# A change to a kernel

A Trainium2 kernel in raw Bass. Each change is traced through the code before it is run; then its result is given, and at the end why.

## The inputs

From the reference program:

~~~python
kernel_name = 'mk_metaformer_d1_conv_nhwc256_r2_0e5ce5'
~~~

The reference program's inputs, by name, type and shape:

~~~text
x: float32 [1, 192, 192, 128]
L0_conv_l_pair: float32 [1, 192, 192, 128]
L0_conv_protein_pair: float32 [1, 192, 192, 128]
L0_conv_inter_pair: float32 [1, 192, 192, 128]
L0_conv_z_mask: float32 [1, 192, 192]
L0_conv_ln_g: float32 [128]
L0_conv_ln_b: float32 [128]
L0_conv_lnc_g: float32 [64]
L0_conv_lnc_b: float32 [64]
L0_conv_Wg1: float32 [128, 64]
L0_conv_bg1: float32 [64]
L0_conv_Wg2: float32 [128, 64]
L0_conv_bg2: float32 [64]
L0_conv_Wg3: float32 [128, 64]
L0_conv_bg3: float32 [64]
L0_conv_W1: float32 [128, 64]
L0_conv_b1: float32 [64]
L0_conv_W2: float32 [128, 64]
L0_conv_b2: float32 [64]
L0_conv_W3: float32 [128, 64]
L0_conv_b3: float32 [64]
L0_conv_Wend: float32 [128, 128]
L0_conv_bend: float32 [128]
L0_conv_Wsum: float32 [64, 128]
L0_conv_bsum: float32 [128]
L0_ffn_Wr: float32 [128, 8]
L0_ffn_br: float32 [8]
L0_ffn_W1: float32 [8, 128, 256]
L0_ffn_b1: float32 [8, 256]
L0_ffn_W2: float32 [8, 256, 128]
L0_ffn_b2: float32 [8, 128]
L0_ffn_gamma: float32 [128]
L0_ffn_beta: float32 [128]
~~~

## The kernel

This version passes the check below. Parts that the changes do not touch are left out, as marked.

~~~python
from contextlib import ExitStack
import concourse.bass as bass
from concourse import mybir
F32 = mybir.dt.float32
F32R = mybir.dt.float32r
I32 = mybir.dt.int32
ALU = mybir.AluOpType
ACT = mybir.ActivationFunctionType
AX = mybir.AxisListType
P = 128
N = 192
CH = 128
HID = 64
BLOCK_A = 16
HALF_A = BLOCK_A // 2
NBLK = N // BLOCK_A
LOW = BLOCK_A
HIGH = HALF_A
TPB = LOW + HIGH
NB_HIGH = N - P
CC = 8
# ... lines 22 to 30 left out
CHUNKS = ((0, 8), (8, 16), (16, 24))
CHUNK_DMAS = (1, 1, 2)
def need(eng, sem, value):
    if isinstance(value, int) and value <= 0:
        return
    eng.wait_ge(sem, value)
class Chain:
    def __init__(self, eng, sem):
        self.eng, self.sem, self.count = eng, sem, 0
# ... lines 40 to 43 left out
def load_tiles(eng, dst, src, n, sem, tiles=(0, TPB)):
    lo, hi = tiles
    for t in range(lo, min(hi, LOW), HALF_A):
        eng.dma_start(dst[:, t:t + HALF_A, :],
                      src[bass.ds(BLOCK_A * n + t, HALF_A), 0:P, :].rearrange("a b c -> b a c")).then_inc(sem, 16)
    if hi > LOW:
        for h in range(2):
            eng.dma_start(dst[64 * h:64 * h + 64, LOW:TPB, :],
                          src[bass.ds(BLOCK_A * n + HALF_A * h, HALF_A), P:N, :].rearrange("a b c -> b a c")
                          ).then_inc(sem, 16)
# ... lines 54 to 56 left out
RSQRT_STEPS = 9
LN_STEPS = 5 + RSQRT_STEPS + 1
def rsqrt_step(v, step, y, t, var):
    if step == 0:
        return v.tensor_scalar(y.bitcast(I32), var.bitcast(I32), -0.5, float(RSQRT_MAGIC), ALU.mult, ALU.add)
    part = (step - 1) % 4
# ... lines 63 to 66 left out
    if part == 2:
        return v.scalar_tensor_tensor(t, t, -1.25 / 0.375 ** 0.5, t, ALU.add, ALU.mult)
    return v.scalar_tensor_tensor(y, t, 1.875, y, ALU.add, ALU.mult)
def ln_step(nc, dve, step, stepped, before, stats, work, channels, mulv, addv, rstd, shift, plus=0.0):
    v = nc.vector
    mean2, m2, diff, sq, var, t = (work[:, k, :] for k in range(6))
    y = rstd
    if step > 0:
        dve.wait_ge(stepped, before + step)
    if step == 0:
        ins = v.tensor_tensor(work[:, 0:2, :].rearrange("p k w -> p w k"), stats[:, :, 1:3], stats[:, :, 4:6], ALU.add)
    elif step == 1:
        ins = v.tensor_tensor(diff, stats[:, :, 1], stats[:, :, 4], ALU.subtract)
    elif step == 2:
        ins = v.scalar_tensor_tensor(sq, diff, 0.25 * mulv, diff, ALU.mult, ALU.mult)
    elif step == 3:
        ins = v.scalar_tensor_tensor(var, m2, mulv / channels, sq, ALU.mult, ALU.add)
    elif step == 4:
        ins = v.tensor_scalar(var, var, addv, None, ALU.add)
    elif step < 5 + RSQRT_STEPS:
        ins = rsqrt_step(v, step - 5, y, t, var)
# ... lines 88 to 114 stand in the diff
        ins = rsqrt_step(v, step - 5, y, t, var)
    else:
        ins = v.scalar_tensor_tensor(shift, mean2, -0.5, y, ALU.mult, ALU.mult)
    ins.then_inc(stepped, 1)
def setup_parts(nc, d, s, ctx, ps):
    sb = lambda name, shape, dt=F32: ctx.enter_context(nc.sbuf_tensor(name, shape, dt))
    sem = lambda name: ctx.enter_context(nc.semaphore(name))
    zm_low = sb("zm_low", [P, N])
# ... lines 123 to 126 left out
    foldc = sb("foldc", [HID, P])
# ... lines 128 to 154 left out
    def gpsimd(pool):
        for dst, src in more_loads:
            pool.dma_start(dst, src).then_inc(more_loaded, 16)
        nc.gpsimd.memset(s["ident"][:], 0.0).then_inc(ident_made, 1)
# ... lines 159 to 161 left out
        nc.gpsimd.memset(s["ones"][:], 1.0).then_inc(const_made, 1)
        nc.gpsimd.memset(zeros[:], 0.0).then_inc(const_made, 1)
        nc.gpsimd.memset(s["ws2"][:], 0.0).then_inc(const_made, 1)
    def vector_first(dve):
# ... lines 166 to 172 left out
        v.tensor_scalar(fold[:], zeros[:], ln_b[:, 0:1], 1.0 / CH, ALU.add, ALU.mult).then_inc(folds_made, 1)
        v.tensor_scalar(foldc[:], zeros[0:HID, :], lnc_b[0:HID, 0:1], 1.0 / HID, ALU.add, ALU.mult).then_inc(folds_made, 1)
        chain.link(v.tensor_scalar(bias_row[:, 0:512], bias_row[:, 0:512], 1.0 / CH, None, ALU.mult))
        v.tensor_scalar(bias_row[:, 512:640], bias_row[:, 512:640], 1.0 / HID, None, ALU.mult).then_inc(folds_made, 1)
# ... lines 177 to 183 left out
            v.scalar_tensor_tensor(s["ws2"][half, CH * h:CH * h + CH], ws_raw[half, :], lnc_g[half, 0:1],
                                   ps[half, 1, 0:CH], ALU.mult, ALU.add)
# ... lines 186 to 192 left out
    def tensor(pe):
# ... lines 194 to 196 left out
        ident = s["ident"]
        for bank, cols in ((2, slice(0, P)), (3, slice(P, N)), (4, slice(64, N))):
# ... lines 199 to 203 left out
        nc.tensor.matmul(ps[:, 0, :], s["ones"][0:1, :], bias_row[:, 0:512], start=False, stop=True).then_inc(folded, 1)
        nc.tensor.matmul(ps[:, 1, 0:CH], foldc[:], ws_raw[0:HID, :], start=True, stop=False)
        nc.tensor.matmul(ps[:, 1, 0:CH], s["ones"][0:1, :], bias_row[:, 512:640], start=False, stop=True).then_inc(folded, 1)
# ... lines 207 to 209 left out
for _s, (_name, _k, _size) in enumerate(PASSES):
# ... lines 211 to 215 left out
STATS_A = [[] for _ in range(NG_A)]
COEFS_A = [[] for _ in range(NG_A)]
# ... lines 218 to 223 left out
IP_TAIL = TPB - IP_SPLIT
EARLY, LATE = 0, 1
EARLY_TILES, LATE_TILES = 2 * TPB + IP_SPLIT, IP_TAIL + TPB
# ... lines 227 to 234 left out
FIRST_STATS = [[] for _ in range(NG_A)]
# ... lines 236 to 245 left out
def chain_step(nc, dve, step, stepped, before, stats, work, parts, rstd, shift, ready):
    v = nc.vector
    tiles = stats.shape[1]
    mean2, m2, diff, sq, var, t = (work[:, q, 0:tiles] for q in range(6))
# ... lines 250 to 253 left out
        ins = v.tensor_tensor(work[:, 0:2, 0:tiles].rearrange("p q w -> p w q"), stats[:, :, 1:3], stats[:, :, 4:6], ALU.add)
    elif step == 1:
        ins = v.tensor_tensor(diff, stats[:, :, 1], stats[:, :, 4], ALU.subtract)
    elif step == 2:
        ins = v.scalar_tensor_tensor(sq, diff, 0.25, diff, ALU.mult, ALU.mult)
    elif step == 3:
        ins = v.scalar_tensor_tensor(var, m2, 1.0 / CH, sq, ALU.mult, ALU.add)
    elif step == 4:
        for lo, hi, factor, addend in parts:
            ins = v.tensor_scalar(var[:, lo:hi], var[:, lo:hi], factor, addend, ALU.mult, ALU.add)
    elif step < 5 + RSQRT_STEPS:
        ins = rsqrt_step(v, step - 5, y, t, var)
    elif step == LN_STEPS - 1:
        ins = v.scalar_tensor_tensor(shift, mean2, -0.5, y, ALU.mult, ALU.mult)
# ... lines 268 to 278 left out
def operand_loads(bufs, d, name, g, a_lo, a_hi):
    lo, hi = CC * a_lo, CC * a_hi
    view = lambda name, rows, g: d[name][rows, bass.ds(g, 1), lo:hi].rearrange("b o c -> b (o c)")
    to = lambda rows=slice(0, P), shift=0: bufs[name][rows, lo + shift:hi + shift]
    low, high, first, second = slice(0, P), slice(P, N), slice(0, 64), slice(64, P)
# ... lines 284 to 292 left out
def project_phase(nc, d, s):
    with ExitStack() as ctx:
        sb = lambda name, shape, dt=F32: ctx.enter_context(nc.sbuf_tensor(name, shape, dt))
        sem = lambda name: ctx.enter_context(nc.semaphore(name))
# ... lines 297 to 299 left out
        work = sb("work_a", [P, 6, EARLY_TILES])
# ... lines 301 to 309 left out
        psT = ctx.enter_context(nc.psum_tensor("psT_a", [P, 2, 512], F32))
        psZ = ctx.enter_context(nc.psum_tensor("psZ_a", [P, 3, 2, 512], F32))
# ... lines 312 to 316 left out
        turned, copied, projected = sem("turned"), sem("copied"), sem("projected")
        gated, masked, multiplied = sem("gated"), sem("masked"), sem("multiplied")
        stored = [sem("stored_ab"), sem("stored_pp"), sem("stored_lp")]
# ... lines 320 to 322 left out
        block = ctx.enter_context(nc.Block())
# ... lines 324 to 409 left out
            def op(x, r, b):
                return nc.scalar.activation(x, x, ACT.Identity, bias=b, scale=r)
            def copy_turned(n, count, grp):
                i, g, t0, size = grp
                act.wait_ge(turned, NG_A * n + count + 1)
                need(act, projected, NG_A * n + count - 1)
                if i == 0:
                    for k, (lo, _) in enumerate(CHUNKS):
                        if t0 == lo:
                            need(act, stored_xT[k], 16 * (n + count // NG_A))
                nc.scalar.copy(turned_x(count, i, t0, size), psT[:, count % 2, 0:size * P]).then_inc(copied, 1)
# ... lines 421 to 442 left out
            def op(x, r, b):
                return nc.gpsimd.tensor_scalar(x, x, r, b, ALU.mult, ALU.add)
            def wait(sem, value):
                wait_by_event(pool, sem, value, pool_passed)
# ... lines 447 to 451 left out
                nc.gpsimd.tensor_tensor(by_group(s["tri"][:, TPB * n + 4 * g:TPB * n + 4 * g + 4, :]),
                                        by_group(ip_prod[:, g % 4, :].rearrange("p (t c) -> p t c", t=4)),
                                        ab3, ALU.mult).then_inc(q_made, 1)
# ... lines 455 to 479 left out
            def turn(n, count, grp):
                i, g, t0, size = grp
                pe.wait_ge(normed_act, NG_A * n + count + 1)
                pe.wait_ge(normed_pool, NG_A * n + count + 1)
                need(pe, copied, NG_A * n + count - 1)
                for j in range(size):
                    ins = nc.tensor.transpose(psT[:, count % 2, j * P:j * P + P], tiles_in[i][:, t0 + j, :], s["ident"][:])
                ins.then_inc(turned, 1)
# ... lines 488 to 502 left out
        def _(dve):
# ... lines 504 to 513 left out
            def coef_step(n, chain, step):
                nonlocal chains
                if step == 0:
                    dve.wait_ge(statted[chain], n + 1)
                if chain == EARLY:
                    lo, hi, parts = 0, EARLY_TILES, [(0, EARLY_TILES, 1.0, EPS5)]
                else:
                    lo, hi = IP_TAIL if n == 0 else 0, IP_TAIL if n == NBLK else LATE_TILES
                    ends = ((0, IP_TAIL, 1.0, EPS5), (IP_TAIL, LATE_TILES, 1.0 + EPS5, EPS5 * EPS6))
                    parts = [(a - lo, b - lo, factor, addend) for a, b, factor, addend in ends if lo <= a and b <= hi]
                now = chain_coefs[chain][:, :, lo:hi]
                chain_step(nc, dve, step, own, LN_STEPS * chains, chain_stats[chain][:, lo:hi], work, parts, now[:, 0], now[:, 1],
                           coefs_ready[chain])
                chains += step == CHAIN_STEPS - 1
            def body(n, last):
                for G, (i, g, t0, size) in enumerate(GROUPS_A):
                    coefs, tiles = COEFS_A[G], STATS_A[G]
                    if n == 0:
                        tiles = FIRST_STATS[G] + [(i_, ahead_by, t_) for i_, ahead_by, t_ in tiles
# ... lines 533 to 552 left out
                    gate = sig[:, G % 2, :]
                    if i == 0:
                        z = psZ[:, G % 3, :, :]
                        gate = gate[:, 0:size * 3 * HID].rearrange("p (t c) -> p t c", t=size)
                        v.tensor_tensor(out, z[:, :, 0:3 * HID].rearrange("p t (g c) -> p t g c", c=CC),
                                        gate.rearrange("p t (g c) -> p t g c", c=CC), ALU.mult).then_inc(multiplied, 1)
                    else:
                        z = psZ[:, G % 3, 0, :].rearrange("p (t c) -> p t c", t=size)[:, :, 0:HID]
                        gate = gate[:, 0:size * HID].rearrange("p (t c) -> p t c", t=size)
# ... lines 562 to 580 left out
def load_turned(eng, d, s, n, k):
    lo, hi = CHUNKS[k]
    eng.dma_start(mix_buffers(s)[1][:, n % 2, lo:hi, :].rearrange("p t c -> p (t c)"),
                  d["s_xT"][bass.ds(n, 1), :, lo * P:hi * P].rearrange("o p c -> (o p) c")).then_inc(s["loaded_xT"][n % 2][k], 16)
# ... lines 585 to 589 left out
def triangle_phase(nc, d, s):
    with ExitStack() as ctx:
        sb = lambda name, shape, dt=F32: ctx.enter_context(nc.sbuf_tensor(name, shape, dt))
        sem = lambda name: ctx.enter_context(nc.semaphore(name))
# ... lines 594 to 602 left out
        psT = ctx.enter_context(nc.psum_tensor("psT_b", [P, 2, 2, 512], F32))
        psO = ctx.enter_context(nc.psum_tensor("psO_b", [P, 4, 512], F32))
        loaded = s["operands_loaded"]
        turned, copied, summed, taken = sem("turned_b"), sem("copied_b"), sem("summed_b"), sem("taken_b")
        packed_act, packed_pool, packed_dve = sem("packed_act"), sem("packed_pool"), sem("packed_dve")
        block = ctx.enter_context(nc.Block())
        PAIRS_B = NCG * PAIR
        def place(Q):
            g, q = divmod(Q, PAIR)
            return g, g % 2, q
# ... lines 613 to 617 left out
        def pair_of(operand, Q, rows=slice(0, P)):
# ... lines 619 to 621 left out
        def _(sp):
# ... lines 623 to 636 left out
        def _(pe):
            ident = s["ident"]
            def turn(Q):
                g, par, q = place(Q)
                if q == 0:
                    pe.wait_ge(loaded[par], 16 * N_LOADS * (g // 2 + 2 - par))
                need(pe, copied, Q - 1)
                wide, high = psT[:, Q % 2, 0, 0:2 * N], psT[:, Q % 2, 1, 0:2 * N]
                ends = lambda ap: ap.rearrange("p (e j) -> p e j", e=2)[:, :, P:N]
                for half, a in ((wide, 0), (high, P)):
                    for e in range(2):
                        nc.tensor.transpose(half[:, N * e:N * e + P], row(par, "ab1_low", a, 2 * q + e), ident[:])
                    ins = nc.tensor.transpose(ends(half), row(par, "ab1_high", a, 2 * q), ident[:])
                ins.then_inc(turned, 1)
            turn(0)
            for C in range(HID):
                Q, e = divmod(C, 2)
                if e == 0:
                    pe.wait_ge(copied, Q + 1)
                    pe.wait_ge(packed_act, Q + 1)
                    pe.wait_ge(packed_pool, Q + 1)
                    pe.wait_ge(packed_dve, Q + 1)
                need(pe, taken, 2 * (C - 3))
                out = psO[:, C % 4, :]
                steps = [(sta[:, Q % 2, e, :], mov[:, Q % 2, e, :]) for sta, mov in ((ab1T, pp_now), (lp_now, ab2_now), (sta_now, mov_now))]
                for k, (sta, mov) in enumerate(steps):
                    nc.tensor.matmul(out[:, 0:N], sta[:, 0:P], mov, start=(k == 0), stop=(k == 2))
                for k, (sta, mov) in enumerate(steps):
                    for h in range(2):
                        part = mov.rearrange("p (n u) -> p n u", u=LOW)[:, :, HIGH * h:HIGH * h + HIGH]
# ... lines 667 to 672 left out
        def _(act):
            for Q in range(PAIRS_B):
                may_pack(act, Q)
                nc.scalar.copy(pp_now[:, Q % 2], pair_of(pp_low, Q)).then_inc(packed_act, 1)
                act.wait_ge(turned, Q + 1)
                nc.scalar.copy(ab1T[:, Q % 2].rearrange("p e j -> p (e j)"), psT[:, Q % 2, 0, 0:2 * N])
                nc.scalar.copy(sta_now[0:64, Q % 2].rearrange("p e j -> p (e j)"), psT[0:64, Q % 2, 1, 0:2 * N]).then_inc(copied, 1)
        @block.gpsimd
        def _(pool):
            for Q in range(PAIRS_B):
                may_pack(pool, Q)
                nc.gpsimd.tensor_copy(lp_now[:, Q % 2], pair_of(lp_low, Q))
                nc.gpsimd.tensor_copy(mov_now[:, Q % 2], pair_of(mov_high, Q)).then_inc(packed_pool, 1)
        @block.vector
        def _(dve):
            tri = s["tri"][:].rearrange("p (n u) c -> p n u c", u=TPB)
            def pack(Q):
                may_pack(dve, Q)
                nc.vector.tensor_copy(ab2_now[:, Q % 2], pair_of(ab2_low, Q))
                nc.vector.tensor_copy(sta_now[64:P, Q % 2], pair_of(sta_high, Q, slice(64, P))).then_inc(packed_dve, 1)
            def add(tiles, part):
                nc.vector.tensor_tensor(tiles, part, tiles, ALU.add).then_inc(taken, 1)
            pack(0)
            for C in range(HID):
                if C % 2 == 0 and C // 2 + 1 < PAIRS_B:
                    pack(C // 2 + 1)
                dve.wait_ge(summed, C + 1)
# ... lines 700 to 943 stand in the diff
                  d["s_x2"][bass.ds(n, 1), :, lo * CH:hi * CH].rearrange("o p c -> (o p) c")).then_inc(s["x2_loaded"][k], 16)
def norm_x2(nc, s, n, g, i):
    t = 4 * g + i
    r, b = (s["coef_2"][:, q, bass.ds(TPB * n + t, 1)] for q in range(2))
    ins = nc.vector.tensor_scalar(s["xh_d"][:, g % 2, i, :], s["x2"][:, t, :], r, b, ALU.mult, ALU.add)
    if i == 3:
        ins.then_inc(s["normed_d"], 1)
def route_phase(nc, d, s):
    with ExitStack() as ctx:
        sb = lambda name, shape, dt=F32: ctx.enter_context(nc.sbuf_tensor(name, shape, dt))
        sem = lambda name: ctx.enter_context(nc.semaphore(name))
        E = EXPERTS
# ... lines 956 to 960 left out
        sq = sb("router_squares", [1, 3, E, E])
# ... lines 962 to 970 left out
        summed_shift, mean_made, turned, mean_kept, logits = (
# ... lines 972 to 976 left out
        block = ctx.enter_context(nc.Block())
# ... lines 978 to 980 left out
        def _(pool):
# ... lines 982 to 986 left out
        def _(sp):
# ... lines 988 to 991 left out
            for k in ("gamma", "beta"):
                sp.dma_start(s[k][:], d[k].rearrange("(o c) -> o c", o=1).broadcast_to([P, CH])).then_inc(affine_loaded, 16)
# ... lines 994 to 1005 left out
        def _(pe):
            ones = s["ones"]
# ... lines 1008 to 1010 left out
            nc.tensor.matmul(ps[:, 0, 0:1], mean[:], ones[:, 0:1], start=False, stop=True).then_inc(turned, 1)
# ... lines 1012 to 1014 left out
            nc.tensor.matmul(ps[0:1, 1, 0:E], ones[0:1, 0:1], br[:], start=False, stop=True).then_inc(logits, 1)
            pe.wait_ge(weights_made, 1)
            nc.tensor.matmul(ps[:, 2, 0:2], ones[0:1, :], w_pair[:], start=True, stop=True).then_inc(weights_spread, 1)
            pe.wait_ge(experts_loaded, 8 * 16)
            nc.tensor.transpose(ps[:, 0, 0:NCHUNK], b1_rows[:], s["ident"][0:NCHUNK, 0:NCHUNK]).then_inc(b1_turned, 1)
            pe.wait_ge(b2_made, 1)
            nc.tensor.matmul(ps[:, 3, 0:CH], ones[0:1, :], b2_row[:], start=True, stop=True).then_inc(b2_spread, 1)
        @block.scalar
        def _(act):
            act.wait_ge(max_made, 1)
            nc.scalar.activation(vec[:, 0], ps[0:1, 1, 0:E], ACT.Exp, bias=scal[:, 0:1], accum_out=scal[:, 1:2]).then_inc(own_a, 1)
            act.wait_ge(probs_ready, 1)
            nc.scalar.activation(vec[:, 3], vec[:, 2], ACT.Exp, bias=scal[:, 3:4], accum_out=scal[:, 4:5]).then_inc(own_a, 1)
            act.wait_ge(gap_made, 1)
            nc.scalar.activation(scal[:, 6:7], scal[:, 5:6], ACT.Exp).then_inc(own_a, 1)
        @block.vector
        def _(dve):
            chain = Chain(dve, own)
# ... lines 1033 to 1039 stand in the diff
            dve.wait_ge(logits, 1)
            L(v.reduce_max(scal[:, 2:3], ps[0:1, 1, 0:E], AX.X))
            v.tensor_scalar(scal[:, 0:1], scal[:, 2:3], -1.0, None, ALU.mult).then_inc(max_made, 1)
            dve.wait_ge(own_a, 1)
            L(v.reciprocal(scal[:, 7:8], scal[:, 1:2]))
            L(v.tensor_scalar(vec[:, 1], vec[:, 0], scal[:, 7:8], None, ALU.mult))
            L(v.tensor_scalar(vec[:, 2], vec[:, 1], CAPACITY / TOKENS, None, ALU.min))
            L(v.reduce_max(scal[:, 2:3], vec[:, 2], AX.X))
            v.tensor_scalar(scal[:, 3:4], scal[:, 2:3], -1.0, None, ALU.mult).then_inc(probs_ready, 1)
            by_f = vec[:, 2].unsqueeze(1).broadcast_to([1, E, E])
            by_e = vec[:, 2].unsqueeze(2).broadcast_to([1, E, E])
            dve.wait_ge(below_made, 2)
            v.tensor_tensor(sq[:, 0], by_f, by_e, ALU.is_gt)
            L(v.tensor_tensor(sq[:, 1], by_f, by_e, ALU.is_equal))
            L(v.tensor_tensor(sq[:, 1], sq[:, 1], below, ALU.mult))
            L(v.tensor_tensor(sq[:, 0], sq[:, 0], sq[:, 1], ALU.add))
            v.reduce_sum(vec[:, 4], sq[:, 0], AX.X)
# ... lines 1057 to 1081 left out
            v.scalar_tensor_tensor(b2_row[:], b2_raw[:, 0, :], w_col[0:1, 0:1], b2_raw[:, 1, :], ALU.mult, ALU.add).then_inc(b2_made, 1)
# ... lines 1083 to 1093 left out
CHAINS_D = [(GROUPS_D * n + lo, GROUPS_D * n + hi) for n in range(NBLK)
# ... lines 1095 to 1098 left out
for _c, (_first, _end) in enumerate(CHAINS_D):
    for _step in range(LN_STEPS):
# ... lines 1101 to 1115 left out
def ffn_phase(nc, d, s):
    with ExitStack() as ctx:
        sb = lambda name, shape, dt=F32: ctx.enter_context(nc.sbuf_tensor(name, shape, dt))
        sem = lambda name: ctx.enter_context(nc.semaphore(name))
        G4 = 4 * CH
        x2 = s["x2"]
# ... lines 1122 to 1125 left out
        stats, work, coef = sb("stats_d", [P, TPB, 6]), sb("work_d", [P, 6, TPB]), sb("coef_d", [P, 2, 2, TPB])
        psT = ctx.enter_context(nc.psum_tensor("psT_d", [P, 2, 512], F32))
        psH = ctx.enter_context(nc.psum_tensor("psH_d", [P, NCHUNK, 512], F32))
        psY = ctx.enter_context(nc.psum_tensor("psY_d", [P, 2, 512], F32))
        loaded, stored = s["x2_loaded"], [sem(f"stored_out_{i}") for i in range(len(CHUNKS))]
        normed = s["normed_d"]
        turned, copied, raised, gelued, lowered = (sem(f"{k}_d") for k in ("turned", "copied", "raised", "gelued", "lowered"))
# ... lines 1133 to 1135 left out
        statted, stepped = sem("statted_d"), sem("coef_stepped_d")
        block = ctx.enter_context(nc.Block())
        NG = GROUPS_D
        def place(G):
            return G // NG, G // NG % 2, G % NG
# ... lines 1141 to 1143 left out
        def _(sp):
            def store(G):
                n, par, g = place(G)
                k = g // 2
                lo, hi = CHUNKS[k]
# ... lines 1149 to 1175 left out
        def _(act):
            def op(out, x, r, b):
                return nc.scalar.activation(out, x, ACT.Identity, bias=b, scale=r)
            def copy_turned(G):
                act.wait_ge(turned, G + 1)
                need(act, raised, NCHUNK * (G - 1))
                nc.scalar.copy(xT_high[:, G % 2, :], psT[:, G % 2, :]).then_inc(copied, 1)
# ... lines 1183 to 1197 left out
        def _(pe):
            def turn(G):
                pe.wait_ge(normed, G + 1)
                need(pe, split, G - 1)
                for i in range(4):
                    ins = nc.tensor.transpose(psT[:, G % 2, i * P:i * P + P], xh[:, G % 2, i, :], s["ident"][:])
                ins.then_inc(turned, 1)
# ... lines 1205 to 1229 left out
            def op(out, x, r, b):
                return nc.gpsimd.tensor_scalar(out, x, r, b, ALU.mult, ALU.add)
# ... lines 1232 to 1284 left out
            def coef_step(c, step):
                first, end = CHAINS_D[c]
                n, par, g = place(first)
                tiles = slice(4 * g, 4 * (g + end - first))
                if step == 0:
                    dve.wait_ge(statted, end)
                    need(dve, stepped, LN_STEPS * c)
                    need(dve, scaled, NG * (n - 1))
                ln_step(nc, dve, step, stepped, LN_STEPS * c, stats[:, tiles], work[:, :, tiles], CH, 1.0, EPS5,
                        coef[:, par, 0, tiles], coef[:, par, 1, tiles])
# ... lines 1295 to 1363 left out
        chunk_sems = lambda name: [ctx.enter_context(nc.semaphore(f"{name}_{k}")) for k in range(len(CHUNKS))]
        s["loaded_x"] = [chunk_sems(f"loaded_xc{par}") for par in range(2)]
        s["loaded_xT"] = [chunk_sems(f"loaded_xT{par}") for par in range(2)]
# ... lines 1367 to 1370 left out
        with nc.sbuf_tensor("tri", [P, NBLK * TPB, HID], F32) as tri:
# ... lines 1372 to 1374 left out
            with nc.psum_tensor("psR", [P, 512], F32) as psR:
# ... lines 1376 to 1398 left out
~~~

## The check

Each version is built for the chip and then run in the instruction-level simulator with its race detector on. The run must end, and the outputs must be finite and agree with the reference within bounds. A version can fail by a data race, a semaphore race, a deadlock, NaN or inf, wrong values, a read of memory that it has not written, or a refusal by the build. The simulator fills memory that was never written with NaN and refuses most reads of bytes that still belong to an earlier tile.

## Change 1, to the kernel above

~~~diff
--- before.py
+++ after.py
@@ -88,27 +88,24 @@
     else:
         ins = v.scalar_tensor_tensor(shift, mean2, -0.5, y, ALU.mult, ALU.mult)
     ins.then_inc(stepped, 1)
-KINDS_C = 2
-TRI_KIND, X2_KIND = 0, 1
-def ln_pair_step(nc, dve, step, stepped, before, stats, work, channels, coefs):
+def ln_mix_step(nc, dve, step, stepped, before, stats, work, channels, coefs):
     v = nc.vector
-    kinds = [k for k in range(KINDS_C) if channels[k]]
-    lo, hi = kinds[0], kinds[-1] + 1
-    part = lambda ap: ap[:, lo:hi, :].rearrange("p k w -> p (k w)")
-    mean2, m2, diff, sq, var, t = (part(work[:, q]) for q in range(6))
-    y, shift = part(coefs[:, 0]), part(coefs[:, 1])
-    of = stats[:, lo:hi].rearrange("p k w s -> p (k w) s")
+    lo, hi = channels[0][0], channels[-1][1]
+    mean2, m2, diff, sq, var, t = (work[:, q, lo:hi] for q in range(6))
+    y, shift = coefs[:, 0, lo:hi], coefs[:, 1, lo:hi]
+    of = stats[:, lo:hi]
     if step > 0:
         dve.wait_ge(stepped, before + step)
     if step == 0:
-        ins = v.tensor_tensor(work[:, 0:2, lo:hi, :].rearrange("p q k w -> p (k w) q"), of[:, :, 1:3], of[:, :, 4:6], ALU.add)
+        ins = v.tensor_tensor(work[:, 0:2, lo:hi].rearrange("p q w -> p w q"), of[:, :, 1:3], of[:, :, 4:6], ALU.add)
     elif step == 1:
         ins = v.tensor_tensor(diff, of[:, :, 1], of[:, :, 4], ALU.subtract)
     elif step == 2:
         ins = v.scalar_tensor_tensor(sq, diff, 0.25, diff, ALU.mult, ALU.mult)
     elif step == 3:
-        for k in kinds:
-            ins = v.scalar_tensor_tensor(work[:, 4, k, :], work[:, 1, k, :], 1.0 / channels[k], work[:, 3, k, :], ALU.mult, ALU.add)
+        for first, end, width in channels:
+            ins = v.scalar_tensor_tensor(work[:, 4, first:end], work[:, 1, first:end], 1.0 / width, work[:, 3, first:end],
+                                         ALU.mult, ALU.add)
     elif step == 4:
         ins = v.tensor_scalar(var, var, EPS5, None, ALU.add)
     elif step < 5 + RSQRT_STEPS:
@@ -700,244 +697,245 @@
                 src = psO[:, C % 4, :]
                 add(tri[:, :, 0:LOW, C], src[:, 0:N].rearrange("p (n u) -> p n u", u=LOW))
                 add(tri[:, :, LOW:TPB, C], src[:, N:N + N // 2].rearrange("p (n u) -> p n u", u=HIGH))
-PAIRS = TPB // 2
 CHUNK_OF = [k for k, (lo, hi) in enumerate(CHUNKS) for _ in range(lo, hi)]
+QUADS = TPB // 4
+SLOTS_C = QUADS * NBLK
+X2_RING = 3
+TRI_GROUPS = ((0, 6), (6, 12), (12, 21), (21, 33), (33, 45), (45, 57), (57, 72))
+X2_GROUPS = ((0, 12), (12, 24), (24, 36), (36, 48), (48, 60), (60, 66), (66, 72))
+CHAINS_C = [(TRI_GROUPS[0], None), (TRI_GROUPS[1], None), (TRI_GROUPS[2], None), (TRI_GROUPS[3], X2_GROUPS[0]),
+            (TRI_GROUPS[4], X2_GROUPS[1]), (TRI_GROUPS[5], X2_GROUPS[2]), (TRI_GROUPS[6], X2_GROUPS[3]),
+            (None, X2_GROUPS[4]), (None, X2_GROUPS[5]), (None, X2_GROUPS[6])]
+TRI_COLS = 4 * max(hi - lo for lo, hi in TRI_GROUPS)
+X2_COLS = 4 * max(hi - lo for lo, hi in X2_GROUPS)
+TRI_CHAIN = {q: c for c, (tri, _) in enumerate(CHAINS_C) if tri for q in range(*tri)}
+X2_CHAIN = {q: c for c, (_, x2) in enumerate(CHAINS_C) if x2 for q in range(*x2)}
+MEASURED = [[] for _ in range(SLOTS_C)]
+for _c, _from, _to in ((1, 0, 2), (2, 2, 8), (3, 8, 13), (4, 13, 25), (5, 25, 37), (6, 37, 49)):
+    _tiles = range(4 * CHAINS_C[_c][0][0], 4 * CHAINS_C[_c][0][1])
+    for _k, _t in enumerate(_tiles):
+        MEASURED[_from + _k * (_to - _from) // len(_tiles)].append(_t)
+CHAIN_STEPS_C = LN_STEPS + 1
+CHAIN_SLOTS = {1: (2, 2), 2: (8, 2), 3: (13, 3), 4: (25, 3), 5: (37, 3), 6: (49, 3), 7: (61, 3), 8: (67, 3), 9: (73, 1)}
+STEPS_C = {}
+for _c, (_from, _n) in CHAIN_SLOTS.items():
+    for _step in range(CHAIN_STEPS_C):
+        STEPS_C.setdefault(_from + _step * _n // CHAIN_STEPS_C, []).append((_c, _step))
+ROUTED_IN = {}
+for _lo, _hi, _from, _per in ((0, 12, 17, 1), (12, 24, 29, 1), (24, 36, 41, 1), (36, 48, 53, 1), (48, 60, 65, 2), (60, 66, 71, 3),
+                              (66, 72, 73, 6)):
+    for _q in range(_lo, _hi):
+        ROUTED_IN.setdefault(_from + (_q - _lo) // _per, []).append(_q)
+LAST_C = 73
 def mix_phase(nc, d, s):
     with ExitStack() as ctx:
         sb = lambda name, shape, dt=F32: ctx.enter_context(nc.sbuf_tensor(name, shape, dt))
         sem = lambda name: ctx.enter_context(nc.semaphore(name))
         x_in, xT_in = mix_buffers(s)
-        x2 = sb("x2_c", [P, 2, TPB, CH])
-        coefs = sb("coefs_c", [P, 2, 2, KINDS_C, TPB])
-        coef_t, coef_2 = coefs[:, :, :, TRI_KIND, :], coefs[:, :, :, X2_KIND, :]
-        tri_n = sb("tri_n", [P, 4, 2, HID])
-        triT, gate, y = sb("triT_c", [P, 2, P]), sb("end_gate", [P, 2, 2, CH]), sb("y_c", [P, 2, 2, CH])
-        stats = sb("stats_c", [P, 2, KINDS_C, TPB, 6])
-        stats_t, stats_x = stats[:, :, TRI_KIND], stats[:, :, X2_KIND]
-        work = sb("work_c", [P, 6, KINDS_C, TPB])
+        x2 = sb("x2_c", [P, X2_RING, TPB, CH])
+        coefs = sb("coefs_c", [P, 2, TRI_COLS + X2_COLS])
+        coef_t = sb("coef_t", [P, 2, NBLK * TPB])
+        coef_2 = s["coef_2"]
+        tri_n = sb("tri_n", [P, 3, 4, HID])
+        triT, gate, y = sb("triT_c", [P, 2, 2 * P]), sb("end_gate", [P, 2, 4, CH]), sb("y_c", [P, 2, 4, CH])
+        stats = sb("stats_c", [P, 2, TRI_COLS + X2_COLS, 6])
+        work = sb("work_c", [P, 6, TRI_COLS + X2_COLS])
         psT = ctx.enter_context(nc.psum_tensor("psT_c", [P, 2, 512], F32))
         psZ = ctx.enter_context(nc.psum_tensor("psZ_c", [P, 2, 512], F32))
         psW = ctx.enter_context(nc.psum_tensor("psW_c", [P, 2, 512], F32))
-        chunk_sems = lambda name: [sem(f"{name}_{k}") for k in range(len(CHUNKS))]
         loaded_x = s["loaded_x"]
-        stored = [chunk_sems(f"stored_x2{par}") for par in range(2)]
-        tri_normed_pool, turned, copied, projected, gated, tri_projected = (
-            sem(k) for k in ("tri_normed_pool", "turned_c", "copied_c", "projected_c", "gated_c", "tri_projected"))
-        tri_normed_act = sem("tri_normed_act")
+        stored = [[sem(f"stored_x2_{ring}_{k}") for k in range(len(CHUNKS))] for ring in range(X2_RING)]
+        tri_normed_pool, tri_normed_act, turned, copied, projected, gated, tri_projected = (
+            sem(k) for k in ("tri_normed_pool", "tri_normed_act", "turned_c", "copied_c", "projected_c", "gated_c", "tri_projected"))
         statted_t, statted_x, pool_passed = sem("statted_t"), sem("statted_x"), sem("pool_passed_c")
-        stepped, shifted_t, coefst_ready, coefs2_ready = (
-            sem(k) for k in ("coefs_stepped_c", "shifted_t", "coefst_ready", "coefs2_ready"))
+        stepped, coefst_ready, coefs2_ready = (sem(k) for k in ("coefs_stepped_c", "coefst_ready", "coefs2_ready"))
         y_made, x2_made, routed = sem("y_made"), sem("x2_made"), s["routed"]
         block = ctx.enter_context(nc.Block())
-        ROUTE_FROM = 10
-        def all_pairs(slot, tail=0):
-            for m in range(NBLK // 2):
-                for par in range(2):
-                    for j in range(PAIRS):
-                        slot(m, par, j)
-            for j in range(tail):
-                slot(NBLK // 2, j // PAIRS, j % PAIRS)
-        def there(m, par):
-            return not isinstance(m, int) or 0 <= 2 * m + par < NBLK
-        def after(m, par, j, k):
-            if j + k >= PAIRS:
-                m, par, j = (m, 1, j - PAIRS) if par == 0 else (m + 1, 0, j - PAIRS)
-            return (m, par, j + k) if there(m, par) else None
-        def next_block(m, par):
-            return (m, 1) if par == 0 else (m + 1, 0)
-        def last_block(m, par):
-            return (m, 0) if par == 1 else (m - 1, 1)
-        def to_measure(m, par, j):
-            if isinstance(m, int) and (m, par) == (0, 0):
-                block = (0, 1) if j < PAIRS // 2 else (1, 0)
-                return [block + (2 * j % PAIRS + i,) for i in range(2)]
-            return [(m + 1, par, j)] if there(m + 1, par) else []
+        def place(Q):
+            return Q // QUADS, Q % QUADS
+        def tri_chains(c):
+            return sum(tri is not None for tri, _ in CHAINS_C[:c + 1])
+        def x2_chains(c):
+            return sum(x2_group is not None for _, x2_group in CHAINS_C[:c + 1])
         @block.sync
         def _(sp):
-            def slot(m, par, j):
-                n = 2 * m + par
-                for k, (lo, hi) in enumerate(CHUNKS):
-                    if j == hi // 2 - 1:
-                        if there(m + 1, par):
-                            sp.wait_ge(projected, PAIRS * n + hi // 2)
-                            load_turned(sp, d, s, n + 2, k)
-                        sp.wait_ge(x2_made, PAIRS * n + hi // 2)
-                        sp.dma_start(d["s_x2"][bass.ds(n, 1), :, lo * CH:hi * CH].rearrange("o p c -> (o p) c"),
-                                     x2[:, par, lo:hi, :].rearrange("p t c -> p (t c)")).then_inc(stored[par][k], 16)
-                        if there(m + 1, par):
-                            load_tiles(sp, x_in[:, par], d["x"], n + 2, loaded_x[par][k], (lo, hi))
-            all_pairs(slot)
-            for par in range(2):
+            for Q in range(SLOTS_C):
+                n, q = place(Q)
+                if q % 2 == 0:
+                    continue
+                k = q // 2
+                lo, hi = CHUNKS[k]
+                if n + 2 < NBLK:
+                    sp.wait_ge(projected, Q + 1)
+                    load_turned(sp, d, s, n + 2, k)
+                sp.wait_ge(x2_made, Q + 1)
+                sp.dma_start(d["s_x2"][bass.ds(n, 1), :, lo * CH:hi * CH].rearrange("o p c -> (o p) c"),
+                             x2[:, n % X2_RING, lo:hi, :].rearrange("p t c -> p (t c)")).then_inc(stored[n % X2_RING][k], 16)
+                if n + 2 < NBLK:
+                    load_tiles(sp, x_in[:, n % 2], d["x"], n + 2, loaded_x[n % 2][k], (lo, hi))
+            for ring in range(X2_RING):
                 for k in range(len(CHUNKS)):
-                    sp.wait_ge(stored[par][k], 16 * NBLK // 2)
-        def norm_tri(wait, op, sem_out, m, par, j, which):
-            n, t = 2 * m + par, 2 * j + which
-            if j == 0:
-                wait(coefst_ready, n + 1)
-            if not isinstance(m, int) or PAIRS * n + j > 3:
-                wait(turned, PAIRS * n + j - 3)
-            op(tri_n[:, j % 4, which, :], s["tri"][:, bass.ds(TPB * n + t, 1), :].rearrange("p o c -> p (o c)"),
-               coef_t[:, par, 0, t:t + 1], coef_t[:, par, 1, t:t + 1]).then_inc(sem_out, 1)
+                    sp.wait_ge(stored[ring][k], 16 * NBLK // X2_RING)
+        def norm_tri(wait, op, sem_out, Q, tiles):
+            c = TRI_CHAIN[Q]
+            if Q == CHAINS_C[c][0][0]:
+                wait(coefst_ready, 2 * tri_chains(c))
+            if Q > 2:
+                wait(turned, Q - 2)
+            for i in tiles:
+                t = 4 * Q + i
+                ins = op(tri_n[:, Q % 3, i, :], s["tri"][:, t, :], coef_t[:, 0, t:t + 1], coef_t[:, 1, t:t + 1])
+            ins.then_inc(sem_out, 1)
         @block.scalar
         def _(act):
             def op(out, x, r, b):
                 return nc.scalar.activation(out, x, ACT.Identity, bias=b, scale=r)
-            def copy_turned(m, par, j):
-                c = PAIRS * (2 * m + par) + j
-                act.wait_ge(turned, c + 1)
-                need(act, tri_projected, c - 1)
-                nc.scalar.copy(triT[:, j % 2, :], psT[:, j % 2, 0:P]).then_inc(copied, 1)
-            def slot(m, par, j):
-                c = PAIRS * (2 * m + par) + j
-                three, one = after(m, par, j, 3), after(m, par, j, 1)
-                if three:
-                    norm_tri(act.wait_ge, op, tri_normed_act, *three, 0)
-                if one:
-                    copy_turned(*one)
-                act.wait_ge(projected, c + 1)
-                need(act, y_made, c - 1)
-                nc.scalar.activation(gate[:, j % 2], psZ[:, j % 2, 0:2 * CH].rearrange("p (t c) -> p t c", t=2),
+            def copy_turned(Q):
+                act.wait_ge(turned, Q + 1)
+                need(act, tri_projected, Q - 1)
+                nc.scalar.copy(triT[:, Q % 2, :], psT[:, Q % 2, 0:2 * P]).then_inc(copied, 1)
+            for Q in range(2):
+                norm_tri(act.wait_ge, op, tri_normed_act, Q, (0, 2))
+            copy_turned(0)
+            for Q in range(SLOTS_C):
+                if Q + 2 < SLOTS_C:
+                    norm_tri(act.wait_ge, op, tri_normed_act, Q + 2, (0, 2))
+                if Q + 1 < SLOTS_C:
+                    copy_turned(Q + 1)
+                act.wait_ge(projected, Q + 1)
+                need(act, y_made, Q - 1)
+                nc.scalar.activation(gate[:, Q % 2], psZ[:, Q % 2, :].rearrange("p (t c) -> p t c", t=4),
                                      ACT.Sigmoid).then_inc(gated, 1)
-            for j in range(3):
-                norm_tri(act.wait_ge, op, tri_normed_act, 0, 0, j, 0)
-            copy_turned(0, 0, 0)
-            all_pairs(slot)
         @block.gpsimd
         def _(pool):
             def op(out, x, r, b):
                 return nc.gpsimd.tensor_scalar(out, x, r, b, ALU.mult, ALU.add)
             def wait(sem, value):
                 wait_by_event(pool, sem, value, pool_passed)
-            def slot(m, par, j):
-                n = 2 * m + par
-                three = after(m, par, j, 3)
-                if three:
-                    norm_tri(wait, op, tri_normed_pool, *three, 1)
-                k = CHUNK_OF[2 * j]
-                pool.wait_ge(y_made, PAIRS * n + j + 1)
-                if 2 * j == CHUNKS[k][0]:
-                    need(pool, stored[par][k], 16 * m)
-                    pool.wait_ge(loaded_x[par][k], 16 * CHUNK_DMAS[k] * (m + 1))
-                if not isinstance(m, int) or m > 0:
-                    pool.wait_ge(routed, PAIRS * (n - 2) + j + 1)
-                nc.gpsimd.tensor_tensor(x2[:, par, 2 * j:2 * j + 2, :], y[:, j % 2], x_in[:, par, 2 * j:2 * j + 2, :],
+            for Q in range(2):
+                norm_tri(wait, op, tri_normed_pool, Q, (1, 3))
+            for Q in range(SLOTS_C):
+                n, q = place(Q)
+                if Q + 2 < SLOTS_C:
+                    norm_tri(wait, op, tri_normed_pool, Q + 2, (1, 3))
+                k = q // 2
+                pool.wait_ge(y_made, Q + 1)
+                if q % 2 == 0:
+                    need(pool, stored[n % X2_RING][k], 16 * (n // X2_RING))
+                    pool.wait_ge(loaded_x[n % 2][k], 16 * CHUNK_DMAS[k] * (n // 2 + 1))
+                need(pool, routed, Q - X2_RING * QUADS + 1)
+                tiles = slice(4 * q, 4 * q + 4)
+                nc.gpsimd.tensor_tensor(x2[:, n % X2_RING, tiles, :], y[:, Q % 2], x_in[:, n % 2, tiles, :],
                                         ALU.add).then_inc(x2_made, 1)
-            for j in range(3):
-                norm_tri(wait, op, tri_normed_pool, 0, 0, j, 1)
-            all_pairs(slot)
         @block.tensor
         def _(pe):
             w_end = s["w_all"][:, 6 * HID:6 * HID + CH]
-            def turn(m, par, j):
-                c = PAIRS * (2 * m + par) + j
-                need(pe, copied, c - 1)
-                pe.wait_ge(tri_normed_act, c + 1)
-                pe.wait_ge(tri_normed_pool, c + 1)
-                nc.tensor.transpose(psT[:, j % 2, 0:P], tri_n[:, j % 4].rearrange("p t c -> p (t c)"), s["ident"][:]
-                                    ).then_inc(turned, 1)
-            def slot(m, par, j):
-                n = 2 * m + par
-                c = PAIRS * n + j
-                if there(m, par):
-                    one = after(m, par, j, 1)
-                    if one:
-                        turn(*one)
-                    k = CHUNK_OF[2 * j]
-                    if 2 * j == CHUNKS[k][0]:
-                        pe.wait_ge(s["loaded_xT"][par][k], 16 * (m + 1))
-                    need(pe, gated, c - 1)
-                    for i in range(2):
-                        ins = nc.tensor.matmul(psZ[:, j % 2, CH * i:CH * i + CH], xT_in[:, par, 2 * j + i, :], w_end,
+            def turn(Q):
+                need(pe, copied, Q - 1)
+                pe.wait_ge(tri_normed_act, Q + 1)
+                pe.wait_ge(tri_normed_pool, Q + 1)
+                for h in range(2):
+                    ins = nc.tensor.transpose(psT[:, Q % 2, P * h:P * h + P],
+                                              tri_n[:, Q % 3, 2 * h:2 * h + 2].rearrange("p t c -> p (t c)"), s["ident"][:])
+                ins.then_inc(turned, 1)
+            def route(Q):
+                n, q = place(Q)
+                c = X2_CHAIN[Q]
+                if Q == CHAINS_C[c][1][0]:
+                    pe.wait_ge(coefs2_ready, x2_chains(c))
+                for k in range(4):
+                    t = 4 * Q + k
+                    ins = nc.tensor.matmul(s["psR"][32 * k:32 * k + 1, 0:CH], coef_2[:, 0, t:t + 1], x2[:, n % X2_RING, 4 * q + k, :],
+                                           start=False, stop=(Q == SLOTS_C - 1))
+                ins.then_inc(routed, 1)
+            nc.tensor.matmul(s["psR"][:, 0:CH], s["ones"][0:HID, :], s["ws2"][0:HID, CH:2 * CH], start=True, stop=False)
+            turn(0)
+            for Q in range(LAST_C + 1):
+                if Q + 1 < SLOTS_C:
+                    turn(Q + 1)
+                if Q < SLOTS_C:
+                    n, q = place(Q)
+                    if q % 2 == 0:
+                        pe.wait_ge(s["loaded_xT"][n % 2][q // 2], 16 * (n // 2 + 1))
+                    need(pe, gated, Q - 1)
+                    for i in range(4):
+                        ins = nc.tensor.matmul(psZ[:, Q % 2, CH * i:CH * i + CH], xT_in[:, n % 2, 4 * q + i, :], w_end,
                                                start=True, stop=True)
                     ins.then_inc(projected, 1)
-                    pe.wait_ge(copied, c + 1)
-                    need(pe, y_made, c - 1)
-                    nc.tensor.matmul(psW[:, j % 2, 0:2 * CH], triT[:, j % 2, :], s["ws2"][:], start=True, stop=True
-                                     ).then_inc(tri_projected, 1)
-                if j >= ROUTE_FROM:
-                    (rm, rpar), pair = last_block(m, par), j - ROUTE_FROM
-                else:
-                    (rm, rpar), pair = (m - 1, par), j + PAIRS - ROUTE_FROM
-                if there(rm, rpar):
-                    if pair == 0:
-                        pe.wait_ge(coefs2_ready, 2 * rm + rpar + 1)
-                    if pair % 2 == 1:
-                        ends = isinstance(rm, int) and 2 * rm + rpar == NBLK - 1 and pair == PAIRS - 1
-                        for k in range(4):
-                            t = 2 * pair - 2 + k
-                            ins = nc.tensor.matmul(s["psR"][32 * k:32 * k + 1, 0:CH], coef_2[:, rpar, 0, t:t + 1], x2[:, rpar, t, :],
-                                                   start=False, stop=ends)
-                        ins.then_inc(routed, 2)
-            nc.tensor.matmul(s["psR"][:, 0:CH], s["ones"][0:HID, :], s["ws2"][0:HID, CH:2 * CH], start=True, stop=False)
-            turn(0, 0, 0)
-            all_pairs(slot, PAIRS + ROUTE_FROM)
+                    pe.wait_ge(copied, Q + 1)
+                    need(pe, y_made, Q - 1)
+                    for h in range(2):
+                        ins = nc.tensor.matmul(psW[:, Q % 2, 2 * CH * h:2 * CH * h + 2 * CH], triT[:, Q % 2, P * h:P * h + P], s["ws2"][:],
+                                               start=True, stop=True)
+                    ins.then_inc(tri_projected, 1)
+                for R in ROUTED_IN.get(Q, []):
+                    route(R)
         @block.vector
         def _(dve):
             v = nc.vector
-            chain_steps = LN_STEPS + 2
-            def stats_tri(m, par, j):
-                n = 2 * m + par
-                for t in (2 * j, 2 * j + 1):
-                    ins = v.bn_stats(stats_t[:, par, t, :], s["tri"][:, bass.ds(TPB * n + t, 1), :].rearrange("p o c -> p (o c)"))
-                if j == PAIRS - 1:
+            def stats_tri(t):
+                c = TRI_CHAIN[t // 4]
+                lo, hi = (4 * edge for edge in CHAINS_C[c][0])
+                ins = v.bn_stats(stats[:, c % 2, TRI_COLS - hi + t, :], s["tri"][:, t, :])
+                if t == hi - 1:
                     ins.then_inc(statted_t, 1)
-            def coef_step(m, par, step):
-                n = 2 * m + par
-                before = LN_STEPS * n
-                tri_there, x2_there = there(m, par), there(m - 1, par)
-                now = coefs[:, par]
+            def stats_x2(Q, i):
+                n, q = place(Q)
+                c = X2_CHAIN[Q]
+                lo, hi = CHAINS_C[c][1]
+                if i == 0:
+                    dve.wait_ge(x2_made, Q + 1)
+                ins = v.bn_stats(stats[:, c % 2, TRI_COLS + 4 * (Q - lo) + i, :], x2[:, n % X2_RING, 4 * q + i, :])
+                if Q == hi - 1 and i == 3:
+                    ins.then_inc(statted_x, 1)
+            def coef_step(c, step):
+                tri, x2_group = CHAINS_C[c]
+                before = LN_STEPS * c
+                channels = []
+                if tri:
+                    lo, hi = (4 * edge for edge in tri)
+                    channels.append((TRI_COLS - (hi - lo), TRI_COLS, HID))
+                if x2_group:
+                    lo2, hi2 = (4 * edge for edge in x2_group)
+                    channels.append((TRI_COLS, TRI_COLS + hi2 - lo2, CH))
+                if step == 0:
+                    if tri:
+                        dve.wait_ge(statted_t, tri_chains(c))
+                    if x2_group:
+                        dve.wait_ge(statted_x, x2_chains(c))
                 if step < LN_STEPS:
-                    if step == 0:
-                        if tri_there:
-                            dve.wait_ge(statted_t, n + 1)
-                        if x2_there:
-                            dve.wait_ge(statted_x, n - 1)
-                            need(dve, routed, PAIRS * (n - 3) + 2)
-                    ln_pair_step(nc, dve, step, stepped, before, stats[:, par], work, (HID if tri_there else 0, CH if x2_there else 0), now)
-                elif step == LN_STEPS:
-                    dve.wait_ge(stepped, before + LN_STEPS)
-                    if tri_there:
-                        v.tensor_scalar(now[:, 1, TRI_KIND, :], now[:, 1, TRI_KIND, :], 1.0, None, ALU.add).then_inc(shifted_t, 1)
-                    if x2_there:
-                        v.tensor_copy(s["coef_2"][:, :, bass.ds(TPB * (n - 2), TPB)], coef_2[:, par]).then_inc(coefs2_ready, 1)
-                elif tri_there:
-                    dve.wait_ge(shifted_t, n + 1)
-                    zm = s["mask"][:, bass.ds(TPB * n, TPB)].unsqueeze(1).broadcast_to([P, 2, TPB])
-                    v.tensor_tensor(coef_t[:, par], coef_t[:, par], zm, ALU.mult).then_inc(coefst_ready, 1)
-            def stats_x2(m, par, j):
-                n = 2 * m + par
-                dve.wait_ge(x2_made, PAIRS * n + j + 1)
-                for t in (2 * j, 2 * j + 1):
-                    ins = v.bn_stats(stats_x[:, par, t, :], x2[:, par, t, :])
-                if j == PAIRS - 1:
-                    ins.then_inc(statted_x, 1)
-            def slot(m, par, j):
-                n = 2 * m + par
-                now, ahead, behind = there(m, par), there(*next_block(m, par)), there(*last_block(m, par))
-                first, per = (6, 7) if isinstance(m, int) and (m, par) == (0, 0) else (1, 3)
-                for part in range(max(per, 4)):
-                    if (ahead or behind) and j >= first and part < per and per * (j - first) + part < chain_steps:
-                        coef_step(*next_block(m, par), per * (j - first) + part)
-                    if part == 1 and now:
-                        c = PAIRS * n + j
-                        dve.wait_ge(tri_projected, c + 1)
-                        dve.wait_ge(gated, c + 1)
-                        need(dve, x2_made, c - 1)
-                        v.tensor_tensor(y[:, j % 2], psW[:, j % 2, 0:2 * CH].rearrange("p (t c) -> p t c", t=2),
-                                        gate[:, j % 2], ALU.mult).then_inc(y_made, 1)
-                    if part == 2:
-                        if j > 0 and now:
-                            stats_x2(m, par, j - 1)
-                        if j == 0 and behind:
-                            stats_x2(*last_block(m, par), PAIRS - 1)
-                    if part == 3:
-                        for pair in to_measure(m, par, j):
-                            stats_tri(*pair)
-            for j in range(PAIRS):
-                stats_tri(0, 0, j)
-            for step in range(chain_steps):
-                coef_step(0, 0, step)
-            all_pairs(slot, ROUTE_FROM)
+                    ln_mix_step(nc, dve, step, stepped, before, stats[:, c % 2], work, channels, coefs)
+                    return
+                dve.wait_ge(stepped, before + LN_STEPS)
+                if tri:
+                    cols, zm = slice(TRI_COLS - (hi - lo), TRI_COLS), s["mask"][:, lo:hi]
+                    v.tensor_tensor(coef_t[:, 0, lo:hi], coefs[:, 0, cols], zm, ALU.mult).then_inc(coefst_ready, 1)
+                    v.scalar_tensor_tensor(coef_t[:, 1, lo:hi], coefs[:, 1, cols], 1.0, zm, ALU.add, ALU.mult).then_inc(coefst_ready, 1)
+                if x2_group:
+                    v.tensor_copy(coef_2[:, :, lo2:hi2], coefs[:, :, TRI_COLS:TRI_COLS + hi2 - lo2]).then_inc(coefs2_ready, 1)
+            def make_y(Q):
+                dve.wait_ge(tri_projected, Q + 1)
+                dve.wait_ge(gated, Q + 1)
+                need(dve, x2_made, Q - 1)
+                v.tensor_tensor(y[:, Q % 2], psW[:, Q % 2, :].rearrange("p (t c) -> p t c", t=4), gate[:, Q % 2],
+                                ALU.mult).then_inc(y_made, 1)
+            for t in range(4 * TRI_GROUPS[0][1]):
+                stats_tri(t)
+            for step in range(CHAIN_STEPS_C):
+                coef_step(0, step)
+            for Q in range(LAST_C + 1):
+                steps = STEPS_C.get(Q, [])
+                measured = MEASURED[Q] if Q < SLOTS_C else []
+                for part in range(max(5, len(steps))):
+                    if part < len(steps):
+                        coef_step(*steps[part])
+                    if part == 0 and Q < SLOTS_C:
+                        make_y(Q)
+                    if 1 <= part <= 4 and 1 <= Q <= SLOTS_C:
+                        stats_x2(Q - 1, part - 1)
+                    share = -(-len(measured) // 5)
+                    for t in measured[share * part:share * part + share]:
+                        stats_tri(t)
 def load_x2(eng, d, s, n, k):
     lo, hi = CHUNKS[k]
     eng.dma_start(s["x2"][:, lo:hi, :].rearrange("p t c -> p (t c)"),
@@ -1033,7 +1031,7 @@
             v = nc.vector
             L = chain.link
             v.reduce_sum(shift_sum[:], s["coef_2"][:, 1, :], AX.X).then_inc(summed_shift, 1)
-            dve.wait_ge(s["routed"], PAIRS * NBLK)
+            dve.wait_ge(s["routed"], SLOTS_C)
             v.tensor_copy(mean[:], s["psR"][:, 0:CH]).then_inc(mean_made, 1)
             dve.wait_ge(turned, 1)
             v.tensor_scalar(mean_col[:], ps[:, 0, 0:1], 1.0 / TOKENS, None, ALU.mult).then_inc(mean_kept, 1)
~~~

### Trace

1. The diff in order.
 - `ln_pair_step` becomes `ln_mix_step`: it works on a column range `lo:hi` of `stats`, `work` and `coefs`, with `channels` as (first, end, width) triples.
 - New tables: `QUADS` = 6, `SLOTS_C` = 72, groups, `CHAINS_C`, `MEASURED`, `STEPS_C`, `ROUTED_IN`, `LAST_C`.
 - Buffers: `x2` ring of 3, single `coefs`, full-length `coef_t`, `coef_2` now `s["coef_2"]`, `tri_n` ring of 3, double-width `triT`, `gate` and `y`.
 - Sync, Act, Pool, PE and DVE loops run over four-tile slots.
 - `route_phase` waits for `SLOTS_C` on `routed`.

2. Constants. `TPB` = 24 and `NBLK` = 12, so there are 288 tiles in 72 quads. The widest tri group is (57, 72), giving `TRI_COLS` = 60. The widest x2 group is 12 quads, giving `X2_COLS` = 48. Columns total 108.

3. Do the measured tiles reach the columns that the chain reads? `TRI_COLS - hi + t` for chain 1 (t = 24..47, hi = 48) gives 36..59, and `coef_step` reads (36, 60). The x2 part starts at 60, so a mixed range is contiguous. Chain 3: tri 12..59, x2 60..107. Chain 7: x2 alone, 60..107. Each column has a writer.

4. Are all tiles issued? Chain 1 has 24 tiles over slots 0 and 1, 12 each; `share` = 3 and 5 parts cover 15. Chain 3 has 48 tiles over slots 8..12, at most 10 each, share 2, covering 10. Chain 6 has 60 tiles over 12 slots, 5 each, share 1. The last tile increments `statted_t`, and the waits are 1..7. In x2, `i == 3` falls in part 4, and the part loop has at least 5 trips. Complete.

5. Is `stats[:, c % 2]` reused early? Parity 1: chain 1 steps in slots 2..3, chain 3 tri is measured in 8..12 and x2 in slots 1..12. The overlap with chain 1 is only in time, since x2 columns start at 60. Chain 3 steps in 13..15 and chain 5 measures from 25. Parity 0: chain 2 steps in 8..9, chain 4 measures 13..24 and steps 25..27, chain 6 measures from 37 and steps 49..51, chain 8 measures 61..66 and steps 67..69. Chain 7 measures 49..60 and steps 61..63; chain 9 measures 67..72 and steps in 73. Later steps wait on `stepped`, so the reads have finished.

6. The single `work` and `coefs`: can chain c overwrite what chain c-1 reads? Step `LN_STEPS` of c-1 waits `before + 15` before it reads `coefs`. Chain c first writes `coefs` at its step 5, after five `stepped` waits on instructions of the same strict FIFO queue, issued after those reads. Chains never interleave in `STEPS_C`, and `before = 15 * c` matches their order. Step 3 emits two instructions with one increment on the second; the VectorE queue is FIFO.

7. Values. Formerly shift + 1, then both rows times the mask. Now `coefs[:, 0] * zm` and `(coefs[:, 1] + 1.0) * zm`: equal. Two increments of `coefst_ready` per chain answer `2 * tri_chains(c)`. The x2 chain divides `m2` by 128 and the tri chain by 64.

8. Does the coefficient schedule deadlock? `norm_tri` for group start g runs in iteration g-2. DVE slot s needs Act iteration s, which norms s+2, so the chain must finish by slot g-3. Chain 1: slot 3, g = 6, exactly 3. Chain 2: slot 9, g = 12, exactly 9. Chain 3: 15 against 18. Chains 4, 5, 6: 27, 39, 51 against 30, 42, 54. None blocks. At slot 3, PE `turn(4)` needs norms through quad 4, from iteration 2.

9. `tri_n` ring: norm Q waits `turned >= Q - 2`, meaning turns 0..Q-3. Q = 3 waits for turn 0, the former occupant. Q = 71 waits for turns 0..68. The start norms 0, 1 and 2 unblock `turn(0)`, `turn(1)` and `turn(2)`. Act increments after tiles 0 and 2, Pool after 1 and 3. The Trainium skill (GPSIMD Engine Reference) says each Q7 core finishes its share of N before N+1, so the final Pool increment covers the first write.

10. PSUM. `psT` holds two 128-column transposes; `psZ` four 128-column matmuls; `psW` two 256-column matmuls, each exactly within one 2 KiB bank. A second `start=True` in the bank clears bits but, per the PSUM page of the Trainium skill, not data, and nothing accumulates afterwards there. Writers are held by `copied >= Q-1`, `gated >= Q-1` and `y_made >= Q-1`, so Q-2 has left its bank. Printed tensors take 2 + 2 + 2 + 1 banks.

11. Data layout: each transpose puts two 64-channel tiles on 128 partitions, and `ws2` is 256 wide with diagonal halves. h = 0 yields tiles 0 and 1; h = 1 yields 2 and 3, matching `(t c)` with t = 4. `triT` is guarded by `tri_projected >= Q-1`, `gate` by `y_made >= Q-1`, `y` by `x2_made >= Q-1`.

12. `x2` ring. Pool at Q = 18 needs `routed >= 1`, from `route(0)` in PE slot 17. That needs chain 3, done in DVE slot 15, which needs only x2 through quad 14. Middle: Q = 30 needs route(12) in slot 29, chain 4 done at 27. Q = 66 needs route(48) in slot 65, chain 7 done at 63. Q = 71 needs 54 routed, reached in slot 67. Route(60) in 71 waits 6 and chain 8 ends at 69. Routes 66..71 in PE slot 73 wait 7, and DVE slot 73 needs nothing from PE. No cycle.

13. Is the stats read of an old `x2` ordered before Pool overwrites it? Route waits `coefs2_ready`, which follows `statted_x`; `routed` then carries that to Pool. The store is covered by `stored[n % 3][k] >= 16 * (n // 3)`: block 3 waits 16, block 11 waits 48, final wait 64 for four blocks per ring. Closed.

14. Loads. Sync acts at odd q, k = q//2. `xT` is refilled after `projected >= Q+1`, `x_in` after `x2_made >= Q+1`. Waits are `16 * (n // 2 + 1)` and `16 * CHUNK_DMAS[k] * (n // 2 + 1)`, so block 2 waits for round 2. The chunk counts 1, 1, 2 match `load_tiles`.

15. Routing. The opening `start=True` matmul sets the bits of all partitions and 128 columns before any `start=False`. Quad 71 is last and carries `stop`. 72 increments meet `SLOTS_C`. `coef_2` keeps its [P, 2, 288] layout for later readers.

16. Space. Mix buffers take x2 36864, coefs 864, coef_t 2304, tri_n 3072, triT 2048, gate 4096, y 4096, stats 5184, work 2592: 61120 bytes, about 25 KB more than before. With tri 73728, and x and xT 49152 together, the sum is 184000. The allocation of operand buffers beside these is left out, so the total cannot be formed. Other users of `PAIRS` or `KINDS_C` are also not printed.

17. Forecast: no printed line breaks. The riskiest new access is Pool's overwrite of the three-deep `x2` ring, closed by `need(pool, routed, Q - X2_RING * QUADS + 1)` behind `coefs2_ready`. The leftover risk is an SBUF refusal from unseen buffers. A pass is expected.

Verdict before the run: it passes the check (chance of passing: 83 in 100).

### Result

The version passed the check.

## Why change 1 passed

A near version failed with a data race:

~~~text
RaceCondition: Single-core race (core 0)
READ(stats_c) without proper synchronization with prior op WRITE(stats_c) which is DVE instruction #2191, but this READ is only synchronized with DVE instructions through #2189.
Prior Instruction I-16267 : DVE BNStats out=[dt.float32@stats_c_set+948:[[1296, 128], [1, 6]]] in=[dt.float32@tri_set+2432:[[18432, 128], [1, 64]]] 
Current Instruction I-16276 : DVE TensorTensor wait:S[statted_t]>=2 out=[dt.float32@work_c_set+36:[[648, 128], [1, 24], [108, 2]]] in=[dt.float32@stats_c_set+865:[[1296, 128], [6, 24], [1, 2]], dt.float32@stats_c_set+868:[[1296, 128], [6, 24], [1, 2]]] op=AluOpType.add  update:S[coefs_stepped_c]++1
~~~

From that version to this one:

~~~diff
--- before.py
+++ after.py
@@ -934,5 +934,6 @@
                     if 1 <= part <= 4 and 1 <= Q <= SLOTS_C:
                         stats_x2(Q - 1, part - 1)
-                    for t in measured[part::5] if part < 5 else []:
+                    share = -(-len(measured) // 5)
+                    for t in measured[share * part:share * part + share]:
                         stats_tri(t)
 def load_x2(eng, d, s, n, k):
~~~

The easiest place to break is the single increment of `statted_t` per tri chain. It sits on tile `hi - 1`, and `coef_step` waits for it before reading every column. It speaks for the whole group only if that tile is issued last.

`MEASURED` fills the slots in rising tile order. In slot 1 chain 1 has tiles 36 to 47. With `share` = 3, `measured[share * part:share * part + share]` issues 36–38, 39–41, 42–44 and 45–47, so 47 comes last.

The near version used `measured[part::5]`: 36, 41, 46; then 37, 42, 47; then 38, 43; 39, 44; 40, 45. The increment fired with six tiles still to issue. The message shows it. The BNStats #2191 reads `tri_set+2432`, tile 38, and writes `stats_c_set+948`, column 50 of parity 1. The TensorTensor I-16276 waits `S[statted_t]>=2` and reads columns 36 to 59, but is ordered only through #2189.

The rule comes from the message: an increment orders DVE instructions up to its own and none issued later. The VectorE page agrees that program order alone does not make a same-engine read-after-write safe: tile 45 would be the last write before the read. The near version on a chip: not run.

The trace in hindsight. The forecast was right. Step 4 came nearest: its shares of 3, 2 and 1 and its waits 1..7 recount correctly. It shows that every tile is issued and then says "Complete", without asking whether tile `hi - 1` is issued after the others, the very point on which the near version failed. Step 9 is false in "The start norms 0, 1 and 2": the start loops are `range(2)`, so they make 0 and 1, and norm 2 comes in iteration 0. Step 16's doubt about space and about other users of `PAIRS` and `KINDS_C` rested on left-out lines; the passing build settles it.

To carry over. Where one increment on the highest-numbered item stands for a group, and a change redistributes the group over slots and parts, list the real issue order and check that this item comes last; a strided slice covers every item but not in that order.
